# A change to a kernel

A Trainium2 kernel in raw Bass. Each change is traced through the code before it is run; then its result is given, and at the end why.

## The inputs

The reference program's inputs, by name, type and shape:

~~~text
x: float32 [4, 512, 512]
ctx_512: float32 [4, 512, 128]
L0_xattn_q_norm_w: float32 [512]
L0_xattn_k_norm_w: float32 [128]
L0_xattn_w_out: float32 [512, 512]
L0_ffn_W_router: float32 [512, 8]
L0_ffn_W_gate: float32 [512, 1376]
L0_ffn_W_up: float32 [512, 1376]
L0_ffn_W_down: float32 [1376, 512]
L0_ffn_sA_gate: float32 [512, 8]
L0_ffn_sB_gate: float32 [8, 1376]
L0_ffn_sA_up: float32 [512, 8]
L0_ffn_sB_up: float32 [8, 1376]
L0_ffn_sA_down: float32 [1376, 8]
L0_ffn_sB_down: float32 [8, 512]
L0_ffn_A_gate: float32 [8, 512, 8]
L0_ffn_B_gate: float32 [8, 8, 1376]
L0_ffn_A_up: float32 [8, 512, 8]
L0_ffn_B_up: float32 [8, 8, 1376]
L0_ffn_A_down: float32 [8, 1376, 8]
L0_ffn_B_down: float32 [8, 8, 512]
L0_ffn_expert_bias: float32 [8]
L1_xattn_W_k: float32 [128, 128]
L1_xattn_b_k: float32 [128]
L1_xattn_ln_gamma: float32 [512]
L1_xattn_ln_beta: float32 [512]
L1_ffn_router_w: float32 [64, 512]
L1_ffn_w_gate: float32 [64, 512, 192]
L1_ffn_w_up: float32 [64, 512, 192]
L1_ffn_w_down: float32 [64, 192, 512]
~~~

## The kernel

This version passes the check below. Parts that the changes do not touch are left out, as marked.

~~~python
import concourse.bass as bass
from concourse import mybir
F32 = mybir.dt.float32
F32R = mybir.dt.float32r
BF16 = mybir.dt.bfloat16
U32 = mybir.dt.uint32
U16 = mybir.dt.uint16
ALU = mybir.AluOpType
ACT = mybir.ActivationFunctionType
AX = mybir.AxisListType.X
P = 128
B, T, C = 4, 512, 512
NT = T // P
KC = C // P
H, G = 16, 4
HPG = H // G
HD = C // H
CKV = G * HD
# ... lines 19 to 35 left out
EDOWN, EREST = KC * 2 * F1, KC * 2 * F1 + C
ECOLS = EREST + CH
NTOK = B * T
SB, GE = 8, 8
SA = CAP // SB
# ... lines 41 to 46 stand in the diff
GATE_BANK, UP_BANK = {1: 4}, {1: 5}
ROWS = NTOK + P
HROW = C + E1
ABSENT = -3.0e38
EPS_LN, EPS_RMS, EPS_SIM = 1e-5, 1e-5, 1e-6
class Chain:
# ... lines 53 to 58 left out
    def post(self, instruction):
        self.n += 1
        instruction.then_inc(self.sem, 1)
        return self.n
    def need(self, n):
        self.engine.wait_ge(self.sem, self.base + n)
    def end(self):
        assert self.n == self.per, (self.sem, self.n, self.per)
def build(nc, x, ctx_in, w, out, hx, acc):
# ... lines 68 to 79 left out
    PS = nc.alloc_psum_tensor("PS", [P, 8 * 512], F32)
    def bank(i, a=0, b=512, parts=P):
        return PS[0:parts, i * 512 + a:i * 512 + b]
# ... lines 83 to 90 left out
    before = sb("before", [P, P], BF16)
# ... lines 92 to 102 left out
    wq_bc = sb("wq_bc", [P, C])
    wkn_bc = sb("wkn_bc", [P, CKV])
    cq = sb("cq", [P, NT, HD])
    sq = sb("sq", [P, NT, HD])
    ck = sb("ck", [P, NT, HD])
    sk = sb("sk", [P, NT, HD])
# ... lines 109 to 130 left out
    XIN = sb("XIN", [P, NT, C])
    CTX = sb("CTX", [P, NT, CKV])
# ... lines 133 to 141 left out
    XN = sb("XN", [P, NT, C])
# ... lines 143 to 145 left out
    FST6 = sb("FST6", [P, 2 * NT, 6])
    FMV = sb("FMV", [P, 2 * NT, 2])
    fvar, finv = sb("fvar", [P, 2 * NT]), sb("finv", [P, 2 * NT])
    fshift, fsquare = sb("fshift", [P, NT]), sb("fsquare", [P, NT])
    fscale = finv[:, NT:2 * NT]
# ... lines 151 to 225 left out
    assert place["at"] <= tables_base
    place["at"] = xtf_base
    wo_raw = sb("wo_raw", [P, KC, C])
    assert place["at"] <= attention_end
    place["at"] = tail_base + HROW * 4
    ac_raw = sb("ac_raw", [P, KC, PJ])
# ... lines 232 to 237 stand in the diff
        WE += [sb(f"WE{len(WE) + i}", [P, ECOLS]) for i in range(n)]
    xg_base = place["at"]
    XG = [sb(f"XG{s}", [P, HROW]) for s in range(NX)]
    HMT = [sb(f"HMT{s}", [P, 2, P]) for s in range(2)]
    assert place["at"] <= xtf_base
    place["at"] = xg_base
    HIGH4 = [sb(f"HIGH4_{t}", [P, E1 // GE, SA * GE], BF16) for t in range(NT)]
    LOW4 = [[sb(f"LOW4_{i}_{t}", [P, E1 // GE, SB * GE], BF16) for t in range(NT)] for i in range(3)]
# ... lines 246 to 258 left out
    def cols(g, width, at=0, n=None):
        n = width if n is None else n
        return slice(g * width + at, g * width + at + n) if isinstance(g, int) else bass.ds(g * width + at, n)
    def span(e, n):
        return slice(e * n, (e + 1) * n) if isinstance(e, int) else bass.ds(e * n, n)
    def row(g):
        return slice(g, g + 1) if isinstance(g, int) else bass.ds(g, 1)
    def rows(ap, n):
# ... lines 267 to 273 stand in the diff
             "xn_ready xT_ps xT_hi xT_lo pj_ps sig_ready lg_ready lx_ps lx_hi lx_lo wxT_ps wxT_sb "
             "wg_hi wg_lo wd_hi wd_lo gate_ps up_ps sil_ready hid_ready hh_ready hl_ready dn_ps ha_ps "
             "ld_ready ld_hi ld_lo ffn_ps x2_ready "
             "qv_ready xT3_ps xT3_sb o1_ps o1_sb sim_ps y_ready e_ready x3_step x3_ready "
             "xn4_ready xT4_ps xT4_sb lgt_ps lgt_max lgt_exp mk_ready pos_ps pos_taken high_ready low_ready tile_ps "
             "pair_out low_01 own_ready list_ps "
             "rw_sum shift_ready cov_ps cov_sb gam_ready gates_ready hx_stored out_stored dve_step  g_dve g_pool").split()
    S = {n: sem(n) for n in names}
    w_loaded = [sem("w_loaded0"), sem("w_loaded1")]
    M = {n: sem("m_" + n) for n in ("idx xgt_ps xgt_sb gu_ps sil wc hm_twice hm hmt_ps hmt_sb y_ps y_sb added".split())}
# ... lines 284 to 290 left out
    tables_loaded, setup_loaded, setup_dve, setup_act, pool_parts = (sem(n) for n in (
        "tables_loaded", "setup_loaded", "setup_dve", "setup_act", "pool_parts"))
    TURNING = [(ident, w["ident"]), (identb, w["identb"]), (mask_qk, w["mask_qk"])]
    TABLES_LOADED = 16 * (len(TURNING) + 6)
# ... lines 295 to 303 left out
    def alone(engine, name):
        engine.sem_inc(S["alone_" + name], 1)
# ... lines 306 to 354 left out
    class Ring:
# ... lines 356 to 359 left out
        def bank(self, *unit):
            return self.banks[self.at[unit] % len(self.banks)]
        def count(self, at, by):
            return sum(unit[-1] == by for unit in self.order[:at + 1])
        def turn(self, engine, *unit):
            engine.wait_ge(S["ring_ps"], 1 + self.base["ring_ps"] + self.at[unit] + 1)
# ... lines 366 to 396 left out
    with nc.Block() as block:
        @block.sync
        def _(sp):
            def load_batch(b):
# ... lines 401 to 412 stand in the diff
                sp.dma_start(dst[(slice(None),) * len(src.shape)], src).then_inc(setup_loaded, 16)
            sp.dma_start(bk_col[:, :], w["bk"].rearrange("(p a) -> p a", a=1)).then_inc(setup_loaded, 16)
            for dst, src, n in ((gam, w["gamma"], T), (bet, w["beta"], T), (ebias, w["ebias"], E0)):
                sp.dma_start(dst[:, :], bcast(src, n)).then_inc(setup_loaded, 16)
            sp.wait_ge(setup_dve, 1)
            sp.dma_start(hx[NTOK:ROWS, :], ZR[:, :]).then_inc(S["hx_stored"], 16)
            sp.dma_start(out[NTOK:ROWS, :], ZR[:, 0:C]).then_inc(S["out_stored"], 16)
            for t in range(ROWS // P):
                sp.dma_start(acc[t * P:(t + 1) * P, :], ZR[:, 0:C]).then_inc(acc_zeroed, 16)
            sp.wait_ge(acc_zeroed, 16 * (ROWS // P))
            alone(sp, "sp")
            for dst, src in LISTS:
                sp.dma_start(dst[(slice(None),) * len(src.shape)], src).then_inc(lists_loaded, 16)
            def load_expert(e, s):
                sp.dma_start(WE[s][:, :], w["we"][span(e, P), :]).then_inc(expert_loaded[s], 16)
            def feed(b):
                last = b == B - 1
                sp.wait_ge(S["pv_ps"], 1 + G * (b + 1))
# ... lines 431 to 433 left out
                if not last:
                    sp.wait_ge(S["x1_ready"], 1 + NT * (b + 1))
                    sp.wait_ge(S["ctxT_ps"], 1 + b + 1)
                    alone(sp, "sp")
                    load_batch(b + 1)
                def load_w(f, slot):
                    sp.wait_ge(S["wg_hi"], 1 + b * NF + f - 1)
                    sp.wait_ge(S["wg_lo"], 1 + b * NF + f - 1)
                    sp.wait_ge(S["wd_hi"], 1 + b * NF + f - 1)
# ... lines 443 to 445 left out
                for f in range(2, NF):
# ... lines 447 to 451 left out
                    if last and f == NF - 1:
                        sp.wait_ge(S["tile_ps"], 1 + NT * (B - 1))
                        sp.dma_start(SPREAD[:, :, :], w["spread"]).then_inc(spread_loaded, 16)
                if last:
                    sp.wait_ge(S["ffn_ps"], 1 + NT * B)
# ... lines 457 to 462 left out
                sp.dma_start(rows(out[span(b, T), :], NT), X[:, :, :]).then_inc(S["out_stored"], 16)
            def store_rows(b):
                sp.wait_ge(S["gates_ready"], 1 + b + 1)
                alone(sp, "sp")
                sp.dma_start(rows(hx[span(b, T), :], NT), HN[:, :, :]).then_inc(S["hx_stored"], 16)
# ... lines 468 to 471 left out
            sp.wait_ge(S["xn_ready"], 1 + NT * B + 2)
            alone(sp, "sp")
            sp.dma_start(rows(hidden_rows, NT)[:, 0:2, :], HN[:, 0:2, 0:C]).then_inc(S["hx_stored"], 16)
            sp.wait_ge(pool_parts, 3 + 2)
            alone(sp, "sp")
            sp.dma_start(rows(hidden_rows, NT)[:, 2:NT, :], HN[:, 2:NT, 0:C]).then_inc(S["hx_stored"], 16)
            sp.wait_ge(S["gates_ready"], 1 + B)
            alone(sp, "sp")
            sp.dma_start(rows(gate_cols, NT), HN[:, :, C:HROW]).then_inc(S["hx_stored"], 16)
            def reload(e, s, r):
                sp.wait_ge(M["y_ps"], 1 + e + 1 - NW)
                alone(sp, "sp")
                sp.wait_ge(expert_loaded[s], 16 * r)
                alone(sp, "sp")
                load_expert(e, s)
# ... lines 487 to 500 stand in the diff
                pool.wait_ge(S["qab_ready"], 1 + NT * (fb - 1) + t + 1)
                if not isinstance(t, int):
                    alone(pool, "pool")
                pool.tensor_tensor(QR[:, row(t), :], qab[0].unsqueeze(1), qab[1].unsqueeze(1), ALU.add).then_inc(S["q_ready"], 1)
            gstep = Chain(pool, S["g_pool"], POOL_G)
            def stack_keys(gi, g):
# ... lines 507 to 509 left out
                alone(pool, "pool")
# ... lines 511 to 527 left out
            def first_group(fb):
                pool.wait_ge(S["q_ready"], 1 + NT * (fb + 1))
                pool.wait_ge(S["k_ready"], 1 + fb + 1)
# ... lines 531 to 533 left out
            def power(b, n, t0=0, t1=NT):
                pool.wait_ge(S["norm_in"], 1 + NORMS * b + n)
                dst = sm[5 if n == 3 else 1]
                pool.tensor_tensor(dst[:, t0:t1], sm[0][:, t0:t1], mhalf[:, t0:t1], ALU.pow).then_inc(S["norm_out"], 1)
# ... lines 538 to 541 left out
            def divide_y(b, t0, t1):
                pool.wait_ge(S["e_ready"], 1 + NT * b + t1)
                alone(pool, "pool")
                x3step(pool.tensor_tensor(sm[2][:, t0:t1], ssum[:, t0:t1], minus_one[:, t0:t1], ALU.pow))
            def x3(t):
                x3step(pool.tensor_scalar(Y[:, t, :], Y[:, t, :], sm[2][:, t:t + 1], None, ALU.mult))
                pool.tensor_tensor(X[:, t, :], Y[:, t, :], X[:, t, :], ALU.add).then_inc(S["x3_ready"], 1)
# ... lines 549 to 556 left out
            def ffn(b):
                last = b == B - 1
                def hidden(f, slot):
                    pool.wait_ge(S["hid_ready"], 1 + b * NF + f + 1)
                    pool.wait_ge(S["dn_ps"], 1 + b * NF + f - 1)
# ... lines 562 to 569 left out
                pool.wait_ge(S["dn_ps"], 1 + b * NF)
                hid_split(0)
                hidden_tail(0, 0)
                pool.wait_ge(S["kv_ps"], 1 + b + 1)
# ... lines 574 to 590 left out
            pool.wait_ge(S["stack_T"], 1 + 5)
# ... lines 592 to 605 left out
            for b in range(B - 1):
# ... lines 607 to 611 left out
                pool.wait_ge(S["stack_T"], 1 + 5 * (a + 1))
# ... lines 613 to 635 left out
            pool.wait_ge(S["hx_stored"], 16 * B)
            pool.wait_ge(S["shift_ready"], 1 + 2 * B + 2)
            for t in (2, 3):
                pool.tensor_scalar(HN[:, t, 0:C], X[:, t, :], sm[1][:, t:t + 1], sm[4][:, t:t + 1], ALU.mult,
                                   ALU.add).then_inc(pool_parts, 1)
# ... lines 641 to 648 left out
            def scatter(e, s, r):
# ... lines 650 to 652 left out
                pool.sem_inc(M["added"], 1)
# ... lines 654 to 663 left out
            pool.wait_ge(S["hx_stored"], 16 * (B + 3))
# ... lines 665 to 673 left out
            pool.wait_ge(S["out_stored"], 16 * (B + 1))
# ... lines 675 to 678 left out
            alone(pool, "pool")
# ... lines 680 to 683 left out
                pool.wait_ge(scattered[parity], 16 * (E1 // 2))
            pool.dma_start(out[0:NTOK, :].rearrange("(a f) c -> a (f c)", f=NT),
                           acc[0:NTOK, :].rearrange("(a f) c -> a (f c)", f=NT),
                           accum_op=ALU.add, max_dma_last_dim=8192).then_inc(combined, 16)
# ... lines 688 to 693 stand in the diff
            def first_stacks():
                act.wait_ge(S["f_dve"], FIRST["scaled"])
                for t in range(NT):
                    query_rows(t, 0, P)
                act.wait_ge(S["f_dve"], FIRST["keys"])
# ... lines 699 to 714 left out
            def first_group(fb):
                for item, bk in enumerate(FIRST_STACKS):
                    act.wait_ge(S["stack_T"], 1 + 5 * fb + item + 1)
                    act.activation(([KST] + QST)[item][:, :], bank(bk), ACT.Copy).then_inc(S["stack_sb_a"], 1)
            def exps(a, g, i):
# ... lines 720 to 722 left out
                for n in range(n0, n0 + nh):
                    c0, c = at + (n - n0) * width, t * HPG + n
                    act.activation(prob(t, n), PS[:, c0:c0 + (t + 1) * P], ACT.Exp, bias=NM[:, c:c + 1],
                                   accum_out=SSUM[:, c:c + 1]).then_inc(S["p_ready"], 1)
            def attention(a, turns, b):
                tail = b is not None
                def turned(g, t, n0, nh=1):
                    turns.turn(act, "P", g, t, n0, nh)
                    src = bank(turns.bank("P", g, t, n0, nh), 0, nh * (t + 1) * P)
                    src = src.rearrange("p (n j q) -> p n j q", n=nh, q=P) if t == 1 else src.rearrange(
                        "p (j q) -> p j q", q=P)
                    act.activation(prob_T(t, n0, nh), src, ACT.Copy).then_inc(S["ring_a"], 1)
                def stack(g, item, dst):
                    turns.turn(act, "stack", g, item)
                    act.activation(dst[:, :], bank(turns.bank("stack", g, item)), ACT.Copy).then_inc(S["ring_a"], 1)
                def normed_T(name, t):
                    turns.turn(act, name, t)
                    act.activation(XTF[:, :, t * P:(t + 1) * P], bank(turns.bank(name, t)).rearrange(
                        "p (k q) -> p k q", k=KC), ACT.Copy).then_inc(S["ring_a"], 1)
                def exp_y(t):
                    act.wait_ge(S["y_ready"], 1 + NT * b + t + 1)
                    act.activation(Y[:, t, :], Y[:, t, :], ACT.Exp, bias=nmx[:, t:t + 1],
                                   accum_out=ssum[:, t:t + 1]).then_inc(S["e_ready"], 1)
                def unload(g):
                    act.wait_ge(S["pv_ps"], 1 + a * G + g + 1)
                    act.wait_ge(S["o_ready"], 1 + a * G + g)
                    act.activation(UN[:, :], bank(6), ACT.Copy).then_inc(S["out_sb"], 1)
                def output_high():
                    act.wait_ge(S["o_ready"], 1 + G * (a + 1))
                    act.activation(OTH[:, G - 1, :], OT[:, (G - 1) % 2, :], ACT.Copy).then_inc(S["oT_last_hi"], 1)
# ... lines 753 to 827 left out
            def ffn(b):
                N0, N1 = NF // 2 + 1, NF // 2
                def wg_hi(f, slot, loads):
# ... lines 831 to 834 left out
                def wd_hi(slot):
# ... lines 836 to 864 left out
                def chunk(f, slot, next_loads):
# ... lines 866 to 871 left out
                    if f > 1:
                        act.wait_ge(S["dn_ps"], 1 + b * NF + f - 1)
# ... lines 874 to 876 left out
                for h in range(2):
                    act.wait_ge(S["lx_ps"], 1 + 2 * b + h + 1)
                    act.activation(LX1[0:RE, h, :], bank(6 + h, parts=RE), ACT.Copy).then_inc(S["lx_hi"], 1)
                    act.activation(LX2[:, h, :], bank(6 + h, parts=LRS), ACT.Copy).then_inc(S["lx_hi"], 1)
                act.wait_ge(S["wxT_ps"], 1 + b + 1)
                act.activation(WXT[:, :], bank(3, parts=LR), ACT.Copy).then_inc(S["wxT_sb"], 1)
# ... lines 883 to 889 left out
                act.activation(LDH[:, :], LD[:, :], ACT.Copy).then_inc(S["ld_hi"], 1)
            def last_tail(b):
                for t in range(NT):
                    act.wait_ge(S["xT3_ps"], 1 + t + 1)
                    act.activation(XTF[:, :, t * P:(t + 1) * P], bank(t).rearrange("p (k q) -> p k q", k=KC),
                                   ACT.Copy).then_inc(S["xT3_sb"], 1)
                for half in range(2):
                    act.wait_ge(S["o1_ps"], 1 + half + 1)
                    act.activation(OT1[:, half * 2 * P:(half + 1) * 2 * P], bank(4 + half, 0, 2 * P), ACT.Copy,
                                   scale=float(C) ** -0.5).then_inc(S["o1_sb"], 1)
                def exp_y(t):
                    act.wait_ge(S["y_ready"], 1 + NT * b + t + 1)
                    act.activation(Y[:, t, :], Y[:, t, :], ACT.Exp, bias=nmx[:, t:t + 1],
                                   accum_out=ssum[:, t:t + 1]).then_inc(S["e_ready"], 1)
                def turned(t):
                    act.wait_ge(S["xT4_ps"], 1 + NT * b + t + 1)
                    act.activation(XTF[:, :, t * P:(t + 1) * P], bank(t).rearrange("p (k q) -> p k q", k=KC),
                                   ACT.Copy).then_inc(S["xT4_sb"], 1)
# ... lines 908 to 915 left out
            def last_rows(b):
# ... lines 917 to 922 left out
                act.wait_ge(S["hx_stored"], 16 * (b + 1))
                act.wait_ge(S["shift_ready"], 1 + 2 * B + 2)
                for t in range(2):
                    act.activation(HN[:, t, 0:C], X[:, t, :], ACT.Identity, bias=sm[4][:, t:t + 1],
                                   scale=sm[1][:, t:t + 1]).then_inc(S["xn_ready"], 1)
                low_tile(0)
                for t in range(NT):
                    act.activation(UR[:, t, :], bank(4 + t, 0, E1), ACT.Exp, bias=nmx[:, t:t + 1],
                                   scale=sm[1][:, t:t + 1], accum_out=ssum[:, t:t + 1]).then_inc(S["lgt_exp"], 1)
# ... lines 932 to 973 left out
        def _(dve):
            step = Chain(dve, S["dve_step"], None)
            gstep = Chain(dve, S["g_dve"], DVE_G)
            fstep = Chain(dve, S["f_dve"], KSTEPS["f_dve"])
            def sig(instruction, name, value):
                instruction.then_inc(S[name], 1)
# ... lines 980 to 1011 stand in the diff
                return ap.rearrange("p (h d) -> p h d", d=HD)[:, :, a:z]
            def front_q(fb, t, qab=(QA, QB)):
                sc, mn = fscale[:, t:t + 1], FMV[:, NT + t, 0:1]
                def turned(dst, a0, a1, table, b0, b1):
                    return dve.scalar_tensor_tensor(out=heads(dst, b0, b1), in0=heads(XW, a0, a1), scalar=sc,
                                                    in1=table[:, t, b0:b1].unsqueeze(1).broadcast_to([P, H, b1 - b0]),
                                                    op0=ALU.mult, op1=ALU.mult)
                fstep(dve.scalar_tensor_tensor(out=XW, in0=XIN[:, t, :], scalar=mn, in1=wq_bc[:, :], op0=ALU.subtract,
                                               op1=ALU.mult))
                fstep(turned(qab[0], 0, HD, cq, 0, HD))
                fstep(turned(qab[1], ROT, HD, sq, 0, ROT))
                sig(turned(qab[1], 0, ROT, sq, ROT, HD), "qab_ready", NT * (fb - 1) + t + 1)
            def front_k(fb):
# ... lines 1025 to 1031 left out
                fstep(dve.tensor_tensor(per_row, per_row, wkn_bc[:, :].unsqueeze(1).broadcast_to([P, NT, CKV]), ALU.mult))
                fstep(turned(QA, 0, HD, ck, 0, HD))
                fstep(turned(QB, ROT, HD, sk, 0, ROT))
                fstep(turned(QB, 0, ROT, sk, ROT, HD))
                sig(dve.tensor_tensor(KR[:, :, :].rearrange("p t c -> p (t c)"), QA, QB, ALU.add), "k_ready", fb + 1)
            setup = Chain(dve, setup_dve, None)
            setup(dve.memset(ZR[:, :], 0.0))
            setup(dve.memset(zrow[:, :], 0.0))
            setup(dve.memset(mhalf[:, :], -0.5))
            setup(dve.memset(one[:, :], 1.0))
# ... lines 1042 to 1048 stand in the diff
                    return ap.rearrange("p t (g d) -> p t g d", d=HD)[:, :, :, a:z]
                def turned(dst, a0, a1, table, b0, b1):
                    return dve.tensor_tensor(parts(dst, b0, b1), parts(raw, a0, a1), per_tile(table, b0, b1, n), ALU.mult)
                fstep(dve.tensor_tensor(raw, CTX[:, :, c0:c1], finv[:, 0:NT].unsqueeze(2).broadcast_to([P, NT, c1 - c0]),
# ... lines 1053 to 1058 stand in the diff
            first = [sp.rearrange("p (t c) -> p t c", t=NT) for sp in (XW, QA, QB)]
            def first_turned(dst, a0, a1, table, b0, b1):
                def parts(ap, a, z):
                    return ap.rearrange("p t (h d) -> p t h d", d=HD)[:, :, :, a:z]
                return dve.tensor_tensor(parts(dst, b0, b1), parts(first[0], a0, a1), per_tile(table, b0, b1, HPG),
                                         ALU.mult)
            def first_query(g, part):
                sl = first_columns(g)
                if part == 0:
                    fstep(dve.tensor_tensor(first[0], X[:, :, sl], wq_bc[:, sl].unsqueeze(1).broadcast_to([P, NT, P]),
                                            ALU.mult))
                    fstep.post(first_turned(first[1], 0, HD, cq, 0, HD))
                else:
                    fstep.post(first_turned(first[2], ROT, HD, sq, 0, ROT))
                    fstep(first_turned(first[2], 0, ROT, sq, ROT, HD))
                    sig(dve.tensor_tensor(QR[:, :, sl], first[1], first[2], ALU.add), "q_ready", g + 1)
# ... lines 1075 to 1078 left out
                                  ks[:, :, :, 0, :], ALU.subtract).then_inc(S["stack_ready"], 1)
            def low_query(n):
                dve.wait_ge(setup_act, KEYS_HIGH + NT + n + 1)
                qs = QS[n][:, :, :].rearrange("p t (s r d) -> p t s r d", r=2, s=2)
                dve.tensor_tensor(qs[:, :, 1, :, :], QR[:, :, cols(0, P, n * HD, HD)].unsqueeze(2).broadcast_to(
# ... lines 1084 to 1096 stand in the diff
            low_keys()
            first_query(0, 1)
            for n in range(HPG):
                low_query(n)
            sig(first_keys(HD, CKV, (XW, QA, QB)), "k_ready", 1)
# ... lines 1102 to 1104 left out
            def variances(b, n, eps, t0=0, t1=NT):
                sig(dve.tensor_scalar(sm[0][:, t0:t1], MV[:, t0:t1, 1], eps, None, ALU.add), "norm_in", NORMS * b + n)
# ... lines 1107 to 1116 left out
            def x2(b, t):
                n = ranks_order(b).index(t) + 1
                dve.wait_ge(S["ffn_ps"], 1 + NT * b + n)
                dve.tensor_tensor(X[:, t, :], bank(4 + t), X[:, t, :], ALU.add).then_inc(S["x2_ready"], 1)
# ... lines 1121 to 1138 left out
            def divide_y(b, t0, t1):
                dve.wait_ge(S["e_ready"], 1 + NT * b + t1)
                step(dve.reciprocal(sm[2][:, t0:t1], ssum[:, t0:t1]))
            def x3(t):
                dve.scalar_tensor_tensor(out=X[:, t, :], in0=Y[:, t, :], scalar=sm[2][:, t:t + 1],
                                         in1=X[:, t, :], op0=ALU.mult, op1=ALU.add).then_inc(S["x3_ready"], 1)
# ... lines 1145 to 1147 left out
            def attention(a, turns, b):
# ... lines 1149 to 1154 left out
                def maximum(g, i):
                    gi = a * G + g
                    t, n0, nh, at, width = MAX_UNITS[i]
                    dve.wait_ge(S["s_ps"], 1 + MU * gi + i + 1)
                    src = PS[:, at:at + nh * width].rearrange("p (n k) -> p n k", n=nh)[:, :, 0:(t + 1) * P]
                    dve.tensor_reduce(NM[:, t * HPG + n0:t * HPG + n0 + nh], src, AX, ALU.max,
                                      negate=True).then_inc(S["s_max"], 1)
                def turned(g, t, n0, nh=1):
                    turns.turn(dve, "P", g, t, n0, nh)
                    src = bank(turns.bank("P", g, t, n0, nh), 0, nh * (t + 1) * P)
                    src = src.rearrange("p (n j q) -> p n j q", n=nh, q=P) if t == 1 else src.rearrange(
                        "p (j q) -> p j q", q=P)
                    dve.tensor_copy(prob_T(t, n0, nh), src).then_inc(S["ring_d"], 1)
                def stack(g, item, dst):
                    turns.turn(dve, "stack", g, item)
                    dve.tensor_copy(dst[:, :], bank(turns.bank("stack", g, item))).then_inc(S["ring_d"], 1)
                def divisors(g):
                    dve.wait_ge(S["p_ready"], 1 + GP * (a * G + g + 1))
# ... lines 1173 to 1177 left out
                def normalise(g):
# ... lines 1179 to 1183 left out
                    dve.wait_ge(S["out_sb"], 1 + a * G + g + 1)
# ... lines 1185 to 1353 left out
                dve.wait_ge(S["tile_ps"], 1 + NT * b + 2 * q + 2)
# ... lines 1355 to 1374 left out
                dve.wait_ge(S["tile_ps"], 1 + NT * B)
# ... lines 1376 to 1533 left out
            def last_tail(b):
# ... lines 1535 to 1547 left out
                dve.wait_ge(S["sim_ps"], 1 + 3)
                similarity_variances(b, bank(5, 0, NT), step)
                similarity_scales(b)
                def y(t):
                    dve.wait_ge(S["sim_ps"], 1 + 4 + t)
# ... lines 1553 to 1558 left out
                def top(t):
                    dve.wait_ge(S["lgt_ps"], 1 + b + t + 1)
# ... lines 1561 to 1609 left out
                dve.wait_ge(S["lgt_exp"], 1 + b + NT)
# ... lines 1611 to 1615 left out
                dve.wait_ge(S["hx_stored"], 16 * (b + 1))
# ... lines 1617 to 1647 left out
            def expert(e, s, r):
                expert_T(e - 1, (s - 1) % 2)
                dve.wait_ge(gathered[s], 16 * (r + 1))
                gated(e, s, r)
            experts(dve, expert, 1, E1)
            expert_T(E1 - 1, 1)
        @block.tensor
        def _(pe):
            def three(dst, a, b_, first, last, **kw):
                pe.matmul(dst, a[0], b_[0], start=first, stop=False, **kw)
                pe.matmul(dst, a[0], b_[1], start=False, stop=False, **kw)
                return pe.matmul(dst, a[1], b_[0], start=False, stop=last, **kw)
            def masks(at, nh, width, c):
                per = min(nh, 512 // width)
                for n in range(0, nh, per):
# ... lines 1663 to 1666 left out
            def scores(gi, i):
# ... lines 1668 to 1673 left out
                masks(at, nh, width, t * P).then_inc(S["s_ps"], 1)
            def ranks_out(b, t):
                sl = slice(t * P, (t + 1) * P)
                three(bank(4 + t), (LDH[:, sl], LDL[:, sl]), (bdH[:, :], bdL[:, :]), False, True,
                      skip_group_check=True).then_inc(S["ffn_ps"], 1)
            def keep_clock(bk, n):
                for _ in range(n):
                    pe.matmul(bank(bk).rearrange("p (r k) -> p r k", k=P), identb[:, :],
                              mask_qk[:, :].unsqueeze(1).broadcast_to([P, NT, P]), start=True, stop=True)
            def first_group(fb):
                b = fb - 1
                def stack(item):
                    pe.wait_ge(S["stack_ready"], 1 + 5 * G * fb + item + 1)
                    for t in range(NT):
                        mm = pe.transpose(bank(FIRST_STACKS[item], t * P, (t + 1) * P), ([KS] + QS)[item][:, t, :],
# ... lines 1689 to 1694 stand in the diff
                stack(2)
                if fb > 0:
                    pe.wait_ge(S["ld_ready"], 1 + b + 1)
                stack(3)
                if fb > 0:
                    pe.wait_ge(S["ld_lo"], 1 + b + 1)
                    ranks_out(b, RANKS[0])
                pe.wait_ge(S["stack_sb_a"], 1 + 5 * fb + 3)
# ... lines 1703 to 1706 left out
                pe.wait_ge(S["stack_sb_a"], 1 + 5 * fb + 5)
# ... lines 1708 to 1711 left out
            def attention(a, turns, b):
                tail = b is not None
                def scores_next(g, i):
                    before = (g, i - 2) if i >= 2 else (g - 1, i + 4)
                    pe.wait_ge(S["p_ready"], 1 + GP * (a * G + before[0]) + UNIT_PROBS[before[1]])
# ... lines 1717 to 1719 left out
                def turn(g, t, n0, nh=1):
                    first = {3: 0, 2: 4, 1: 8, 0: 12}[t]
                    pe.wait_ge(S["p_ready"], 1 + GP * (a * G + g) + first + n0 + nh)
                    turns.free(pe, "P", g, t, n0, nh)
                    bk = turns.bank("P", g, t, n0, nh)
# ... lines 1725 to 1728 left out
                    mm.then_inc(S["ring_ps"], 1)
                def stack(g, item):
                    pe.wait_ge(S["stack_ready"], 1 + 5 * (a * G + g) + item + 1)
                    turns.free(pe, "stack", g, item)
                    bk = turns.bank("stack", g, item)
                    for t in range(NT):
                        mm = pe.transpose(bank(bk, t * P, (t + 1) * P), ([KS] + QS)[item][:, t, :], ident[:, :])
                    mm.then_inc(S["ring_ps"], 1)
                def times_v(g):
                    turns.all_out(pe, [unit[:-1] for unit in turns.order if unit[0:2] == ("P", g)])
                    pe.wait_ge(S["out_sb"], 1 + a * G + g)
# ... lines 1740 to 1745 left out
                    mm.then_inc(S["pv_ps"], 1)
                def inverse(g):
                    pe.wait_ge(S["sums_inv"], 1 + a * G + g + 1)
                    turns.free(pe, "inverse", g)
                    bk = turns.bank("inverse", g)
# ... lines 1751 to 1753 left out
                    mm.then_inc(S["ring_ps"], 1)
                def normed_T(t):
                    pe.wait_ge(S["xn4_ready"], 1 + NT * b + t + 1)
                    if t == 0:
                        pe.wait_ge(S["out_sb"], 1 + (a + 1) * G)
                    if t == 3:
                        pe.wait_ge(S["xT4_sb"], 1 + NT * b + 1)
# ... lines 1761 to 1763 left out
                    mm.then_inc(S["xT4_ps"], 1)
                def keys_out():
# ... lines 1766 to 1770 left out
                    mm.then_inc(S["ring_ps"], 1)
                def similarity(t):
                    pe.wait_ge(S["gam_ready"], 1 + b + 1)
                    turns.free(pe, "sim", t)
                    pe.matmul(bank(turns.bank("sim", t)), OT1[:, t * P:(t + 1) * P], KVT[:, :], start=True,
                              stop=True).then_inc(S["ring_ps"], 1)
                def spread():
                    turns.out(pe, "o1")
                    pe.wait_ge(S["cov_sb"], 1 + b + 1)
                    turns.free(pe, "var")
                    pe.matmul(bank(turns.bank("var")), COV[:, :], OT1[:, :], start=True,
                              stop=True).then_inc(S["ring_ps"], 1)
                def spread_rows():
                    turns.out(pe, "var")
                    turns.free(pe, "vrow")
                    bk = turns.bank("vrow")
# ... lines 1787 to 1789 left out
                    mm.then_inc(S["ring_ps"], 1)
                def row_T(t):
                    pe.wait_ge(S["x2_ready"], 1 + NT * b + RANKS.index(t) + 1)
                    turns.free(pe, "xT3", t)
                    bk = turns.bank("xT3", t)
                    for k in range(KC):
                        mm = pe.transpose(bank(bk, k * P, (k + 1) * P), X[:, t, k * P:(k + 1) * P], ident[:, :])
                    mm.then_inc(S["ring_ps"], 1)
                def logits():
                    pe.wait_ge(S["xT4_sb"], 1 + NT * (b + 1))
# ... lines 1800 to 1940 left out
                        one_hots(3, HIGH[t % 2], LOW[t % 2], t % 2 == 0, t % 2 == 1).then_inc(S["tile_ps"], 1)
# ... lines 1942 to 1952 left out
                    one_hots(0, HIGH4[t], LOW4[2][t], False, t == NT - 1).then_inc(S["tile_ps"], 1)
# ... lines 1954 to 1960 left out
            def ffn(b):
# ... lines 1962 to 1989 left out
                def weights(f, slot, h, k0=0, k1=KC):
                    hi, lo = WHI[slot], WLO[slot]
                    for k in range(k0, k1):
                        c0 = k * 2 * P + h * P
                        three(half_bank(f, h), (hi[:, c0:c0 + P], lo[:, c0:c0 + P]), (XTH[:, k, :], XTL[:, k, :]),
                              k == 0, False)
                def lora(f, slot, h):
                    c0 = WB1 + h * P
# ... lines 1998 to 2008 left out
                def down_first():
# ... lines 2010 to 2031 left out
                    mm.then_inc(S["dn_ps"], 1)
                def down(f, slot):
# ... lines 2034 to 2042 left out
                    mm.then_inc(S["dn_ps"], 1)
                pe.wait_ge(S["cov_sb"], 1 + b + 1)
# ... lines 2045 to 2050 left out
                for h in range(2):
                    for t in range(NT):
                        mm = pe.transpose(bank(6 + h, t * P, (t + 1) * P, parts=LRS), LG[:, t, h, :], ident[:, :])
                    mm.then_inc(S["lx_ps"], 1)
                for t in range(NT):
                    mm = pe.transpose(bank(3, t * P, (t + 1) * P, parts=LR), WX[:, t, 0:LR], ident[:, :])
                mm.then_inc(S["wxT_ps"], 1)
# ... lines 2058 to 2078 left out
                three(bank(2, parts=LR), (hi[:, WAD:WAD + LR], lo[:, WAD:WAD + LR]), (HH[slot][:, :], HL[slot][:, :]),
                      False, True, skip_group_check=True).then_inc(S["ha_ps"], 1)
# ... lines 2081 to 2084 left out
                mm.then_inc(S["dn_ps"], 1)
            def last_tail(b):
# ... lines 2087 to 2097 left out
                for half in range(2):
                    pe.wait_ge(S["xT3_sb"], 1 + 2 * half + 2)
# ... lines 2100 to 2102 left out
                    mm.then_inc(S["o1_ps"], 1)
                for half in range(2):
                    pe.wait_ge(S["o1_sb"], 1 + half + 1)
                    pe.matmul(bank(6 + half, 0, 2 * P), COV[:, :], OT1[:, half * 2 * P:(half + 1) * 2 * P], start=True,
                              stop=True).then_inc(S["sim_ps"], 1)
                def similarity(t):
                    pe.matmul(bank(t), OT1[:, t * P:(t + 1) * P], KVT[:, :], start=True,
                              stop=True).then_inc(S["sim_ps"], 1)
                def logits(t):
                    pe.wait_ge(S["xT4_sb"], 1 + NT * b + t + 1)
# ... lines 2113 to 2115 left out
                    mm.then_inc(S["lgt_ps"], 1)
# ... lines 2117 to 2120 left out
                mm.then_inc(S["sim_ps"], 1)
# ... lines 2122 to 2124 left out
                keep_clock(6, 10)
                row_T(0, "x3_ready", "xT4_ps")
                keep_clock(6, 2)
                logits(0)
                row_T(1, "x3_ready", "xT4_ps")
                keep_clock(6, 1)
                row_T(2, "x3_ready", "xT4_ps")
                logits(1)
                row_T(3, "x3_ready", "xT4_ps")
# ... lines 2134 to 2141 stand in the diff
                ffn(b)
                first_group(b + 1)
                attention(b + 1, ring(b + 1), b)
            ffn(B - 1)
            last_tail(B - 1)
# ... lines 2147 to 2185 left out
                expert_in(e, s, r, lambda: expert_T(e - 1, (s - 1) % NW))
                if not last:
                    gathered_T(e + 1, (s + 1) % NW, r + (s + 1) // NW)
                expert_out(e - 1, (s - 1) % NW, r if s else r - 1)
# ... lines 2190 to 2198 stand in the diff
    c = {}
    c["ident"] = np.eye(P, dtype=np.float32)
    bf = mybir.dt.np(BF16)
    c["identb"] = np.eye(P).astype(bf)
# ... lines 2203 to 2220 left out
    c["cos_q"], c["sin_q"], c["cos_k"], c["sin_k"] = tiled(cos * scale), tiled(sin * scale), tiled(cos), tiled(sin)
# ... lines 2222 to 2279 left out
~~~

## The check

Each version is built for the chip and then run in the instruction-level simulator with its race detector on. The run must end, and the outputs must be finite and agree with the reference within bounds. A version can fail by a data race, a semaphore race, a deadlock, NaN or inf, wrong values, a read of memory that it has not written, or a refusal by the build. The simulator fills memory that was never written with NaN and refuses most reads of bytes that still belong to an earlier tile.

## Change 1, to the kernel above

~~~diff
--- before.py
+++ after.py
@@ -41,6 +41,8 @@
 NW = NX = 12
 NY = 6
 AHEAD = 8
+FILL = (38, 6)
+SET_BY_ACT = 64
 FAR = 1024.0
 NORMS = 5
 TURNED_BANK = (6, 7, 4, 5)
@@ -232,6 +234,7 @@
     bd_raw = sb("bd_raw", [LR, C])
     assert place["at"] <= tail_base + NT * HROW * 4
     ZR = HN[:, 0, :]
+    ZB = ZR.bitcast(BF16)
     WE = []
     for base, n in ((tables_base, 4), (xin_base, 1), (qr_base, 1), (region, NW - 6)):
         place["at"] = base
@@ -267,7 +270,7 @@
         return ap.rearrange("(t p) c -> p t c", p=P)
     def bcast(ap, n):
         return ap.rearrange("(a n) -> a n", a=1).broadcast_to([P, n])
-    names = ("x_loaded ctx_loaded f_in f_out f_dve alone_dve alone_pool alone_sp "
+    names = ("x_loaded x_first ctx_loaded f_in f_out f_dve alone_dve alone_pool alone_sp "
              "qab_ready q_ready k_ready norm_in norm_out ctxT_ps ctxT_sb kvT_ps kv_ps kv_act kv_row "
              "stack_ready stack_T stack_sb_a s_ps s_max p_ready ring_ps ring_a ring_d pv_ps out_sb sums_inv o_ready "
              "oT_hi oT_lo oT_last_hi oT_last_lo op_ps x1_ready "
@@ -401,12 +404,16 @@
                 ctx_rows, x_rows = ((ap[b * T:(b + 1) * T, :] if isinstance(b, int) else ap[bass.ds(b * T, T), :])
                                     for ap in (ctx_in, x))
                 sp.dma_start(CTX[:, :, :], rows(ctx_rows, NT)).then_inc(S["ctx_loaded"], 16)
-                sp.dma_start(XIN[:, :, :], rows(x_rows, NT)).then_inc(S["x_loaded"], 16)
+                if b == 0:
+                    sp.dma_start(XIN[:, 0:2, :], rows(x_rows, NT)[:, 0:2, :]).then_inc(S["x_first"], 16)
+                    sp.dma_start(XIN[:, 2:NT, :], rows(x_rows, NT)[:, 2:NT, :]).then_inc(S["x_loaded"], 16)
+                else:
+                    sp.dma_start(XIN[:, :, :], rows(x_rows, NT)).then_inc(S["x_loaded"], 16)
             load_batch(0)
-            for dst, src in ((cq, w["cos_q"]), (sq, w["sin_q"]), (ck, w["cos_k"]), (sk, w["sin_k"])):
+            sp.dma_start(wkn_bc[:, :], bcast(w["wkn"], CKV)).then_inc(tables_loaded, 16)
+            for dst, src in ((ck, w["cos_k"]), (sk, w["sin_k"]), (cq, w["cos_q"]), (sq, w["sin_q"])):
                 sp.dma_start(dst[:, :, :], src).then_inc(tables_loaded, 16)
-            for dst, src, n in ((wq_bc, w["wq"], C), (wkn_bc, w["wkn"], CKV)):
-                sp.dma_start(dst[:, :], bcast(src, n)).then_inc(tables_loaded, 16)
+            sp.dma_start(wq_bc[:, :], bcast(w["wq"], C)).then_inc(tables_loaded, 16)
             for dst, src in TURNING:
                 sp.dma_start(dst[:, :], src).then_inc(tables_loaded, 16)
             for dst, src in CONSTANTS:
@@ -487,14 +494,14 @@
             experts(sp, reload, NW, E1)
         @block.gpsimd
         def _(pool):
-            for name in S:
+            for name in names[SET_BY_ACT:]:
                 if name not in BY_DMA:
                     pool.sem_inc(S[name], 1)
             for name in M:
                 pool.sem_inc(M[name], 1)
             def front_power(fb, n):
                 pool.wait_ge(S["f_in"], 1 + 2 * fb + n)
-                part = slice(NT, 2 * NT) if n == 1 else slice(0, NT)
+                part = slice(0, NT) if n == 1 else slice(NT, 2 * NT)
                 ins = pool.tensor_tensor(finv[:, part], fvar[:, part], mhalf[:, part], ALU.pow)
                 ins.then_inc(S["f_out"], 1)
             def front_q(fb, t, qab=(QA, QB)):
@@ -688,6 +695,9 @@
             pool.wait_ge(combined, 16)
         @block.scalar
         def _(act):
+            for name in names[:SET_BY_ACT]:
+                if name not in BY_DMA:
+                    act.sem_inc(S[name], 1)
             def query_rows(t, c0, c1):
                 act.activation(X[:, t, c0:c1], XIN[:, t, c0:c1], ACT.Identity, bias=fshift[:, t:t + 1],
                                scale=fscale[:, t:t + 1]).then_inc(setup_act, 1)
@@ -980,32 +990,29 @@
                 dve.wait_ge(S[name], 1 + value)
             def front_norms(fb):
                 fstep.base, fstep.n = front_base(fb) if fb else 0, 0
+                def statistics(i0, i1):
+                    alone(dve, "dve")
+                    for i in range(i0, i1):
+                        n = fstep.post(dve.bn_stats(FST6[:, i, :], CTX[:, i, :] if i < NT else XIN[:, i - NT, :]))
+                    return n
+                def aggregates(i0, n):
+                    fstep.need(n)
+                    alone(dve, "dve")
+                    for i in range(i0, i0 + NT):
+                        n = fstep.post(dve.bn_aggr(FMV[:, i, :], FST6[:, i, :]))
+                    fstep.need(n)
                 dve.wait_ge(S["ctx_loaded"], 16 * (fb + 1))
-                alone(dve, "dve")
-                for i in range(2 * NT):
-                    if i == NT:
-                        dve.wait_ge(S["x_loaded"], 16 * (fb + 1))
-                        alone(dve, "dve")
-                    ins = dve.bn_stats(FST6[:, i, :], CTX[:, i, :] if i < NT else XIN[:, i - NT, :])
-                    if i < 2 * NT - 1:
-                        ins.then_inc(S["f_dve"], 1)
-                        fstep.n += 1
-                    else:
-                        fstep(ins)
-                for i in (*range(NT, 2 * NT), *range(NT)):
-                    alone(dve, "dve")
-                    ins = dve.bn_aggr(FMV[:, i, :], FST6[:, i, :])
-                    if i % NT < NT - 1:
-                        ins.then_inc(S["f_dve"], 1)
-                        fstep.n += 1
-                        continue
-                    fstep(ins)
-                    if i >= NT:
-                        sig(dve.tensor_scalar(fvar[:, NT:2 * NT], FMV[:, NT:2 * NT, 1], 1.0 + EPS_RMS, EPS_LN * EPS_RMS,
-                                              ALU.mult, ALU.add), "f_in", 2 * fb + 1)
+                aggregates(0, statistics(0, NT))
                 fstep(dve.tensor_tensor(fsquare[:, :], FMV[:, 0:NT, 0], FMV[:, 0:NT, 0], ALU.mult))
                 fstep(dve.tensor_tensor(fsquare[:, :], fsquare[:, :], FMV[:, 0:NT, 1], ALU.add))
-                sig(dve.tensor_scalar(fvar[:, 0:NT], fsquare[:, :], EPS_RMS, None, ALU.add), "f_in", 2 * fb + 2)
+                sig(dve.tensor_scalar(fvar[:, 0:NT], fsquare[:, :], EPS_RMS, None, ALU.add), "f_in", 2 * fb + 1)
+                if fb == 0:
+                    dve.wait_ge(S["x_first"], 16)
+                    statistics(NT, NT + 2)
+                dve.wait_ge(S["x_loaded"], 16 * (fb + 1))
+                aggregates(NT, statistics(NT + 2 if fb == 0 else NT, 2 * NT))
+                sig(dve.tensor_scalar(fvar[:, NT:2 * NT], FMV[:, NT:2 * NT, 1], 1.0 + EPS_RMS, EPS_LN * EPS_RMS,
+                                      ALU.mult, ALU.add), "f_in", 2 * fb + 2)
             def front_scales(fb):
                 dve.wait_ge(S["f_out"], 1 + 2 * fb + 2)
             def heads(ap, a, z):
@@ -1042,7 +1049,7 @@
             setup(dve.memset(minus_one[:, :], -1.0))
             def per_tile(table, b0, b1, n):
                 return table[:, :, b0:b1].unsqueeze(2).broadcast_to([P, NT, n, b1 - b0])
-            def first_keys(c0, c1, spare):
+            def first_keys(c0, c1, spare, between=lambda: None):
                 n, width = (c1 - c0) // HD, NT * (c1 - c0)
                 raw, ka, kb = (sp[:, 0:width].rearrange("p (t c) -> p t c", t=NT) for sp in spare)
                 def parts(ap, a, z):
@@ -1053,6 +1060,7 @@
                                         ALU.mult))
                 fstep(dve.tensor_tensor(raw, raw, wkn_bc[:, c0:c1].unsqueeze(1).broadcast_to([P, NT, c1 - c0]), ALU.mult))
                 fstep.post(turned(ka, 0, HD, ck, 0, HD))
+                between()
                 fstep.post(turned(kb, ROT, HD, sk, 0, ROT))
                 fstep(turned(kb, 0, ROT, sk, ROT, HD))
                 return dve.tensor_tensor(KR[:, :, c0:c1], ka, kb, ALU.add)
@@ -1084,13 +1092,14 @@
                     [P, NT, 2, HD]), qs[:, :, 0, :, :], ALU.subtract).then_inc(S["stack_ready"], 1)
             front_norms(0)
             setup.need(setup.n)
+            def row_shifts():
+                front_scales(0)
+                fstep(dve.scalar_tensor_tensor(out=fshift[:, :], in0=FMV[:, NT:2 * NT, 0], scalar=-1.0, in1=fscale,
+                                               op0=ALU.mult, op1=ALU.mult))
+                assert fstep.n == FIRST["scaled"], fstep.n
+            dve.wait_ge(tables_loaded, TABLES_LOADED)
             dve.wait_ge(S["f_out"], 1 + 1)
-            fstep(dve.scalar_tensor_tensor(out=fshift[:, :], in0=FMV[:, NT:2 * NT, 0], scalar=-1.0, in1=fscale,
-                                           op0=ALU.mult, op1=ALU.mult))
-            assert fstep.n == FIRST["scaled"], fstep.n
-            dve.wait_ge(tables_loaded, TABLES_LOADED)
-            front_scales(0)
-            fstep(first_keys(0, HD, [XN[:, 3, i * P:(i + 1) * P] for i in range(3)]))
+            fstep(first_keys(0, HD, [XN[:, 3, i * P:(i + 1) * P] for i in range(3)], row_shifts))
             assert fstep.n == FIRST["keys"], fstep.n
             dve.wait_ge(setup_act, QUERY_ROWS)
             first_query(0, 0)
@@ -1689,6 +1698,8 @@
                                           ident[:, :])
                     mm.then_inc(S["stack_T"], 1)
                 stack(0)
+                if fb == 0:
+                    keep_clock(7, FILL[1])
                 stack(1)
                 if b > 0:
                     pe.wait_ge(S["pair_out"], 1 + 2 * b)
@@ -2134,8 +2145,12 @@
                 logits(2)
                 logits(3)
                 last_list()
+            def unread(bk, n):
+                for _ in range(n):
+                    pe.matmul(bank(bk), ZB[:, 0:P], ZB[:, P:P + 512], start=True, stop=True)
+            pe.wait_ge(setup_dve, 1)
+            unread(7, FILL[0])
             pe.wait_ge(tables_loaded, TABLES_LOADED)
-            keep_clock(7, 10)
             first_group(0)
             attention(0, ring(0), None)
             for b in range(B - 1):
@@ -2190,9 +2205,9 @@
             experts(pe, expert, 1, E1)
             expert_T(E1 - 1, (E1 - 1) % NW)
             expert_out(E1 - 1, (E1 - 1) % NW, (E1 - 1) // NW)
-BY_DMA = {"x_loaded", "ctx_loaded", "hx_stored", "out_stored", "dve_step", "g_dve", "g_pool", "f_dve"}
+BY_DMA = {"x_loaded", "x_first", "ctx_loaded", "hx_stored", "out_stored", "dve_step", "g_dve", "g_pool", "f_dve"}
 KSTEPS = {"f_dve": 35, "f_more": 11, "g_dve": 1, "g_pool": 5}
-FIRST = {"scaled": 19, "keys": 25}
+FIRST = {"scaled": 22, "keys": 25}
 def shape_constants():
     import numpy as np
     p = np.arange(P)
~~~

### Trace

1. The hunks in order:
- Constants: `FILL = (38, 6)` and `SET_BY_ACT = 64`.
- `ZB` is a BF16 view of `ZR` (`HN[:, 0, :]`).
- A new semaphore `x_first` is added.
- Sync: batch 0 of `XIN` goes in two halves, on `x_first` and `x_loaded`. The six tables are reordered on `tables_loaded`.
- Pool sets only `names[64:]`. `front_power` n=1 now does `finv[:, 0:NT]`, and n=2 does `NT:2*NT`.
- Act sets `names[:64]`.
- DVE: `front_norms` does the context half, then the x half. `first_keys` gains `between`, and `row_shifts` moves into it.
- PE: `keep_clock(7, 6)` after `stack(0)`. `unread(7, 38)` comes before the tables wait and replaces `keep_clock(7, 10)`.
- `BY_DMA` gains `x_first`, and `FIRST["scaled"]` becomes 22.

2. Does the `f_dve` count agree with FIRST? Context statistics give 4, aggregates 8, two `fsquare` steps 10, x statistics 2+2 to 14, aggregates 18. In `first_keys`, the two raw products give 19 and 20 and `ka` gives 21. `between` runs `fshift` as 22, then `kb` gives 23 and 24, and the final add 25. Both asserts hold (22 and 25). For fb > 0 the count is also 18, as in the old order (8+8+2), so unseen bases stay valid.

3. Are the statistics complete when aggregated? `aggregates(0, statistics(0, NT))` runs `fstep.need(4)` first. For x in batch 0 the first `statistics(NT, NT+2)` reaches 12 and the second 14; `need(14)` on a counter raised by one engine covers all four. The aggregates end with `need(18)` before `fvar` reads FMV. `fsquare` is likewise behind `need(8)`. These reads after writes have semaphore waits, which the Trainium skill's VectorE page requires, since the drain between operations is no fence.

4. Do the halves of `finv` match their signals? DVE writes `fvar[:, 0:NT]` and signals `f_in` 1; pool n=1 raises `slice(0, NT)`. The second signal follows `fvar[:, NT:2*NT]`, and pool n=2 takes that slice. `first_keys` reads `finv[:, 0:NT]` after `f_out >= 2`. `row_shifts` reads `fscale` after `front_scales(0)`, which is `f_out >= 3`. Act reads `fshift` and `fscale` after `f_dve >= 22`, behind both.

5. Is any `XIN` read early? Batch 0 tiles 0 and 1 are behind `x_first >= 16`, tiles 2 and 3 behind `x_loaded >= 16`. The semaphores are separate, each for one DMA, and 16 is the full count. Act's `query_rows` inherits both through `f_dve`. Later batches add 16 each to `x_loaded`, so `16 * (fb + 1)` still holds. `x_first` is in `BY_DMA`, so no engine adds 1 to it.

6. Tables: `wkn`, `ck`, `sk`, `cq`, `sq`, `wq` are six, plus three in TURNING, matching `16 * (3 + 6)` = 144. All waits printed take the whole count, so order is free.

7. `ZB`: HROW is 512+E1 words, so the bf16 view has over 1024 columns; columns 0..639 are used. `setup(dve.memset(ZR...))` is the first setup step and PE waits `setup_dve >= 1`. The product is K=128, M=128, N=512 into one bank, both operands bf16: legal.
Could a later load overwrite ZR under the 38 matmuls? `ac_raw` starts at `tail_base + HROW * 4`, just past row 0. LISTS load after `acc_zeroed` only. Row 0 of HN as a tensor is filled in printed lines only after PE's later work, which follows in PE order.

8. Bank 7: `unread` runs before any other PSUM producer on PE, and no printed reader touches it then. `keep_clock(7, 6)` follows `stack(0)`. Would it destroy the key stack? That needs `FIRST_STACKS[0] == 7`; the definition is left out. A later stack in bank 7 would be rewritten by start-flagged transposes on the same engine. It reads `identb` and `mask_qk`, loaded by then.

9. Which names does act set? Counting: `x_loaded` to `alone_sp` 9, to `kv_row` 20, to `x1_ready` 39, to `lxT`-side `wxT_sb` 51, `ha_ps` 63, `ld_ready` 64. None is lost or set twice, if `S` holds only `names`.

10. Is each initial 1 ordered before its semaphore's waits? Pool's part: DVE's wait on `f_out` follows all pool increments. Act's part: DVE waits `setup_act, QUERY_ROWS` before any printed `stack_ready`, and act raises `setup_act` after its loop. PE and pool (`stack_T`) come later through `stack_ready`. So the attention semaphores are set first.

11. `f_in` is used earlier. `sig` makes DVE wait `f_in >= 2` itself after its first increment, which needs act's 1. The second DVE increment comes after that, so pool's `>= 2` has one possible pair, and `>= 3` needs all three.

12. `f_out` is also used earlier. Increments are act's 1, pool 1, pool 2. DVE's `f_out >= 2` could be met by act + pool 1, or by pool 1 + pool 2 if act stopped between its `f_in` and `f_out` increments. Both sets contain pool 1, the only one needed for `finv[:, 0:NT]`. The next wait is `>= 3` and needs all. So data are safe on every schedule. A strict detector could object to the alternative set. On a normal run act's `f_out` step directly follows its `f_in` step, well before pool's work, and DVE arrives after the table load.

13. Deadlock: act's loop waits for nothing, so `f_in` and `f_out` get their 1. DVE waits `f_out >= 3` after both signals were sent. Act waits 22, which DVE reaches with no need of act. PE's 38 matmuls wait only for the first memset.

14. Weighing: no certain fault is found. The riskiest new access is DVE's `f_out >= 2` wait against initial increments that moved to another engine, since every meeting set includes the needed power; the following `front_scales(0)` closes the rest. The unseen `FIRST_STACKS[0]` is a smaller doubt. The forecast is a pass, with a semaphore race as the main alternative.

Verdict before the run: it passes the check (chance of passing: 66 in 100).

### Result

The version failed with a semaphore race.

~~~text
SemaphoreRace: DVE (I-4000) waits for semaphore $104 f_out >= 2, which can be met by Activation (I-2261) (incremented it to 1), Pool (I-853) (incremented it to 2) and also by Pool (I-853) (incremented it to 2), Pool (I-855) (incremented it to 3): on hardware the wait may pass after either.
~~~

## Trying a fix

Step 12 found it: DVE I-4000 is the `f_out >= 2` wait, Activation I-2261 the moved initial increment, Pool I-853 and I-855 the powers. The repair must order I-2261 before I-853; naming `f_out` before `f_in` does so through Pool's `f_in` wait.

~~~diff
--- before.py
+++ after.py
@@ -271,5 +271,5 @@
     def bcast(ap, n):
         return ap.rearrange("(a n) -> a n", a=1).broadcast_to([P, n])
-    names = ("x_loaded x_first ctx_loaded f_in f_out f_dve alone_dve alone_pool alone_sp "
+    names = ("x_loaded x_first ctx_loaded f_out f_in f_dve alone_dve alone_pool alone_sp "
              "qab_ready q_ready k_ready norm_in norm_out ctxT_ps ctxT_sb kvT_ps kv_ps kv_act kv_row "
              "stack_ready stack_T stack_sb_a s_ps s_max p_ready ring_ps ring_a ring_d pv_ps out_sb sums_inv o_ready "
~~~

Activation now raises `f_out` before `f_in`. Pool's first power needs `f_in >= 2`, hence Activation's `f_in` increment, so `f_out` is already 1 and the second power cannot replace it in the count. The name count and the split at 64 stay. The risk left is a hidden fault: `keep_clock(7, FILL[1])` would destroy the key stack if the left-out `FIRST_STACKS[0]` were 7. That is unlikely, so a pass is expected. Chance of passing: 86 in 100.

The patched version passed the check.

The run confirms that `f_out` before `f_in` removes the race and that no other fault shows in the check; the patched version was not run on a chip. It is a cure: the added order is ScalarE's own. The statement that the repair "must order I-2261 before I-853" is stricter than the rule. Ordering I-2261 before I-855, or I-855 after DVE's wait, would also remove the race. No overlap and no part of the change is given up. The forecast's doubt about `FIRST_STACKS[0]` was a guess at left-out lines. Handing the initial `f_out` increment back to Pool would serve too.

## Why change 1 failed

An increment that a wait for at least a count did not count is safe when it is ordered after the wait, or after the increments that the wait counted. Against such a wait it races only when it is ordered after neither. That the check fails a semaphore race is in its own text.

In the original kernel Pool made the initial increment of `f_out` and both later ones in its own order, so the first two were always the ones counted. In change 1 ScalarE raises `f_out` only after `f_in`, so nothing orders that increment before either of Pool's powers. DVE sends its second `f_in` signal before it waits for `f_out`, so the second power is not ordered after that wait either.

A chip would likely compute correctly here: both sets contain the power for `finv[:, 0:NT]`, and `fscale` is read only after `front_scales(0)` waits for 3. The failing version on a chip is not run.

The trace in hindsight. Step 12 went wrong in its weighing. It listed exactly the two sets of the message, "act + pool 1, or by pool 1 + pool 2", then set them aside because "On a normal run act's `f_out` step directly follows its `f_in` step". That is a timing argument, not an order. The check lists a semaphore race as a failure beside a data race, so safe data do not excuse it. The printed order of the names, Pool's waits on `f_in`, and DVE's two `f_in` signals ahead of its `f_out` wait were enough to forecast it.

Step 14 repeated the error: it said "every meeting set includes the needed power" and that `front_scales(0)` "closes the rest". Both protect the data, and neither makes the wait for 2 unambiguous. Step 10 asked only whether initial increments precede waits, not whether they precede the later increments by another engine. Step 13 said that DVE reaches 22 "with no need of act". That is false: DVE needs act's initial increments of `f_in` and `f_out`. Act makes them before its first wait, so there is still no deadlock.

The counts in steps 2, 3, 6 and 9 hold on recount. Step 11 on `f_in` stands, since DVE waits after its own first increment, and the patched version rests on that same wait.

To carry over. When more than one engine raises a semaphore, as after an initial increment moves, list the increments that each wait for at least a count relies on. If another increment that can replace one of them in the count is ordered neither after the wait nor after the increments counted, by any wait or engine order, this check fails, even where every set that can meet the wait includes the needed write.
